# A change to a kernel

A Trainium2 kernel in raw Bass. Each change is traced through the code before it is run; then its result is given, and at the end why.

## The inputs

From the reference program:

~~~python
kernel_name = 'mk_gnn_ffn_d2_gnn_r8_d0b781'
~~~

The reference program's inputs, by name, type and shape:

~~~text
x: float32 [2500, 256]
src: int32 [80000]
dst: int32 [80000]
edge_type_8: int32 [80000]
L0_gnn_basis: float32 [4, 256, 256]
L0_gnn_comp: float32 [8, 4]
L0_gnn_loop_weight: float32 [256, 256]
L0_gnn_bias_param: float32 [256]
L0_ffn_attention_mask: float32 [8, 1, 1, 512]
L0_ffn_wr: float32 [256, 1]
L0_ffn_br: float32 [1]
L0_ffn_w1: float32 [256, 1024]
L0_ffn_b1: float32 [1024]
L0_ffn_w2: float32 [1024, 256]
L0_ffn_b2: float32 [256]
L1_gnn_g0: float32 [256]
L1_gnn_b0: float32 [256]
L1_gnn_W1a: float32 [256, 256]
L1_gnn_b1a: float32 [256]
L1_gnn_g1: float32 [256]
L1_gnn_bt1: float32 [256]
L1_gnn_W1b: float32 [256, 256]
L1_gnn_b1b: float32 [256]
L1_gnn_W2a: float32 [256, 256]
L1_gnn_b2a: float32 [256]
L1_gnn_g2: float32 [256]
L1_gnn_bt2: float32 [256]
L1_gnn_W2b: float32 [256, 256]
L1_gnn_b2b: float32 [256]
L1_ffn_sW1: float32 [256, 256]
L1_ffn_sb1: float32 [256]
L1_ffn_sW2: float32 [256, 128]
L1_ffn_sb2: float32 [128]
L1_ffn_sW3: float32 [128, 256]
L1_ffn_sb3: float32 [256]
L1_ffn_eW1: float32 [4, 256, 128]
L1_ffn_eb1: float32 [4, 128]
L1_ffn_eW2: float32 [4, 128, 64]
L1_ffn_eb2: float32 [4, 64]
L1_ffn_eW3: float32 [4, 64, 256]
L1_ffn_eb3: float32 [4, 256]
L1_ffn_gW: float32 [256, 4]
L1_ffn_gb: float32 [4]
~~~

## The kernel

This version passes the check below. Parts that the changes do not touch are left out, as marked.

~~~python
from contextlib import ExitStack
import concourse.bass as bass
from concourse import mybir
F32 = mybir.dt.float32
BF16 = mybir.dt.bfloat16
I32 = mybir.dt.int32
U16 = mybir.dt.uint16
ALU = mybir.AluOpType
ACT = mybir.ActivationFunctionType
AX = mybir.AxisListType.X
P = 128
N = 2500
D = 256
KD = D // P
E = 80000
TP = 125
NT = N // TP
TG = 4
G = NT // TG
GN = TP * TG
CH = E // P
CJ = CH // TP
U = 4
PRE = U
PAD = PRE + CH + 3 * U
R = 8
NB = 4
H = 1024
HM = H // P
KEEP = 1249
EPS = 1e-5
NE = 4
EH1, EH2 = 128, 64
FAR = 4096.0
PARTS = 3
EXACT = 254.0
AB_ACT, AB_DVE = (0, 2, 4), (1, 3)
AB = 5
TB = 8
M3 = ((7, 5, 6), (2, 3, 4))
BLOCKS = [(0, 8), (8, 16), (16, 20)]
class Count:
    def __init__(self, sem):
        self.sem, self.base, self.k, self.reg, self.per = sem, 0, 0, None, 0
    def step(self, ins):
        ins.then_inc(self.sem, 1)
        self.k += 1
        return self.at(self.k)
    def at(self, k):
        return self.base + k if self.reg is None else self.reg * self.per + (self.base + k)
    def enter(self, reg, per):
        self.base, self.k, self.reg, self.per = self.base + self.k, 0, reg, per
    def leave(self, trips):
        assert self.k == self.per, (self.k, self.per)
        self.base, self.k, self.reg = self.base + trips * self.per, 0, None
def gnn_ffn_kernel(nc, a, out, h_table, x_table):
    with ExitStack() as ctx:
        def sb(name, shape, dt=F32):
            return ctx.enter_context(nc.sbuf_tensor(name, shape, dt))
        def sem(name):
            return ctx.enter_context(nc.semaphore(name))
        bank = [ctx.enter_context(nc.psum_tensor(f"bank{i}", [P, 512], F32)) for i in range(8)]
        bank16 = [b[:, :].bitcast(BF16) for b in bank]
        class Area:
            def __init__(self, name, words):
                self.t, self.words, self.n = sb(name, [P, words]), words, 0
            def take(self, words, parts=P, dt=None):
                v = self.t[0:parts, self.n:self.n + words]
                self.n += words
                assert self.n <= self.words, (self.n, self.words)
                return v if dt is None else v.bitcast(dt)
            def anew(self, at=0):
                self.n = at
                return self
        NH = N // 2
        X = sb("X", [TP, NT, D])
# ... lines 77 to 80 left out
        ident = sb("ident", [P, P])
        ident16 = sb("ident16", [P, P], BF16)
        ones = sb("ones", [P, P])
# ... lines 84 to 88 left out
        tile_lo = sb("tile_lo", [NT, 1])
        tile_hi = sb("tile_hi", [NT, 1])
        earlier = sb("earlier", [TP, TG * NE * NE])
        src_of = sb("src_of", [P, PAD], I32)
        dst_of = sb("dst_of", [P, PAD])
        rng = sb("rng", [1, 3 * NT], I32)
# ... lines 95 to 108 left out
        comp_bc = sb("comp_bc", [P, R * NB])
# ... lines 110 to 112 left out
        cmax = sb("cmax", [TP, 2, CJ])
        lohi = sb("lohi", [NT, 2])
# ... lines 115 to 123 left out
        W0 = adj.take(KD * (R + 1) * D).rearrange("p (k n) -> p k n", k=KD)
        basis = adj.take(NB * KD * D).rearrange("p (b k o) -> p b k o", b=NB, k=KD)
        hst = adj.take(2 * R * D, TP).rearrange("p (u n) -> p u n", u=2)
        pT0 = adj.take(KD * GN).rearrange("p (k n) -> p k n", k=KD)
        edge_i = adj.take(3 * CJ * P, TP, I32).rearrange("p (a n) -> p a n", a=3)
        edge_f = adj.take(3 * CJ * P, TP).rearrange("p (a n) -> p a n", a=3)
        spread = adj.take(2 * CH, TP).rearrange("p (a n) -> p a n", a=2)
        near = adj.take(CH, NT)
        chunk_no = adj.take(CH, NT)
        bias_row = adj.take(D, 1)
        lo_row = adj.take(2 * NT, 1)
# ... lines 135 to 142 left out
        hrow_of = mid.take(PAD, P, I32)
        agg = low.anew().take(NT * D, TP).rearrange("p (t d) -> p t d", t=NT)
        AT = adj.anew().take(NT * NH, TP, BF16).rearrange("p (t n) -> p t n", t=NT)
        at_flat = adj.anew().take(NT * NH, TP, BF16)
        XT = rows.anew().take(KD * N).rearrange("p (k n) -> p k n", k=KD)
        mid.anew()
        WB = mid.take(N)
# ... lines 150 to 158 left out
        Y = rows.anew().take(NT * D, TP).rearrange("p (t d) -> p t d", t=NT)
        Ys = mid.anew().take(PARTS * NT * D // 2, TP, BF16).rearrange("p (t s d) -> p t s d", s=PARTS, t=NT)
        ZT = mid.anew(mid.words - KD * N).take(KD * N).rearrange("p (g k n) -> p g k n", g=G, k=KD)
# ... lines 162 to 186 left out
        sb3_row, gb_row = adj.take(D, 1), adj.take(NE, 1)
        small = adj.take(8 * TG * NE, TP).rearrange("p (i n) -> p i n", i=8)
        pair = adj.take(2 * TG * NE * NE, TP).rearrange("p (i n) -> p i n", i=2)
        ld_edges, ld_x, ld_w0 = sem("ld_edges"), sem("ld_x"), sem("ld_w0")
        ld_small, ld_ffn, ld_gin, ld_moe = sem("ld_small"), sem("ld_ffn"), sem("ld_gin"), sem("ld_moe")
        consts = sem("consts")
        dve_order = sem("dve_order")
        dve_passed, sp_passed, pool_passed = sem("dve_passed"), sem("sp_passed"), sem("pool_passed")
        edges_f, edges_t, edges_ev = sem("edges_f"), sem("edges_t"), sem("edges_ev")
        spread_ok, spread_bc, lohi_ok, lohi_t, rng_ok = (sem(n) for n in (
            "spread_ok", "spread_bc", "lohi_ok", "lohi_t", "rng_ok"))
        ln_var, ln_rstd, ln_nrm, ln_t, ln_ev, ln_kept = (sem(n) for n in (
            "ln_var", "ln_rstd", "ln_nrm", "ln_t", "ln_ev", "ln_kept"))
        w0_ok, h_mm, h_act, h_dve, hst_free, h_stored, table_ok = (sem(n) for n in (
            "w0_ok", "h_mm", "h_act", "h_dve", "hst_free", "h_stored", "table_ok"))
        hst_dma = [sem(f"hst_dma{i}") for i in range(2)]
        used, hot, slot_ok = sem("used"), sem("hot"), sem("slot_ok")
# ... lines 204 to 220 left out
        LN = {"stage0": 0, "stage1": 1, "stage2": 2, "stage3": 3}
        @block.sync
        def _(sp):
            def node_dma(dst, src, lo, hi, s):
                sp.dma_start(dst(0, lo), src(0, lo)).then_inc(s, 16)
                sp.dma_start(dst(lo, hi), src(lo, hi)).then_inc(s, 16)
            for i, name in enumerate(("src", "edge_type_8", "dst")):
                v = a[name].rearrange("(p n) -> p n", p=TP)
                node_dma(lambda l, h: edge_i[l:h, i, :], lambda l, h: v[l:h, :], 112, TP, ld_edges)
            xv = a["x"].rearrange("(t p) d -> p t d", p=TP)
            node_dma(lambda l, h: X[l:h, :, :], lambda l, h: xv[l:h, :, :], 112, TP, ld_x)
            sp.dma_start(basis, a["L0_gnn_basis"].rearrange("b (k p) o -> p b k o", p=P)).then_inc(ld_w0, 16)
            sp.dma_start(W0[:, :, R * D:(R + 1) * D],
                         a["L0_gnn_loop_weight"].rearrange("(k p) o -> p k o", p=P)).then_inc(ld_w0, 16)
            sp.dma_start(comp_bc[:, :], a["L0_gnn_comp"].rearrange("r b -> (r b)").partition_broadcast(P)).then_inc(ld_w0, 16)
            sp.dma_start(bias_row, a["L0_gnn_bias_param"].unsqueeze(0)).then_inc(ld_w0, 16)
            hv = h_table.rearrange("(t p r) o -> t p (r o)", p=TP, r=R)
            with sp.Fori(0, NT // 2) as g:
                for u in range(2):
# ... lines 240 to 243 left out
                    for lo, hi in ((0, 112), (112, TP)):
                        sp.dma_start(hv[bass.ds(g * 2 + u, 1), lo:hi, :].rearrange("a p n -> (a p) n"),
                                     hst[lo:hi, u, :]).then_inc(hst_dma[u], 16)
                    sp.wait_ge(hst_dma[u], g * 32 + 32)
                    sp.sem_inc(hst_free, 1)
# ... lines 249 to 251 left out
            sp.dma_start(w2, a["L0_ffn_w2"].rearrange("(k p) n -> p k n", p=P)).then_inc(ld_ffn, 16)
            sp.dma_start(b2_row, a["L0_ffn_b2"].unsqueeze(0)).then_inc(ld_ffn, 16)
            sp.wait_ge(f2e, 4 + NT)
            for i, name in enumerate(("L1_gnn_W1a", "L1_gnn_W1b", "L1_gnn_W2a", "L1_gnn_W2b")):
# ... lines 256 to 318 left out
            def col(dst, name, **kw):
                pool.dma_start(dst, a[name].rearrange("(m p) -> p m", **kw)).then_inc(ld_small, 16)
# ... lines 321 to 330 left out
            def ln_root(g, ln):
                pool.wait_ge(ln_var, g + (ln * G + 1))
                pool.tensor_tensor(rstd[:, bass.ds(g * TG, TG)], veps[:, :], half[0:TP, 0:TG], ALU.pow).then_inc(ln_rstd, 1)
# ... lines 334 to 385 left out
        def _(dve):
            order = Count(dve_order)
            def link(ins):
                dve.wait_ge(dve_order, order.step(ins))
            dve.wait_ge(ld_edges, 96)
            order.step(nc.vector.tensor_copy(edge_f[:, 0, :], edge_i[:, 0, :]))
            order.step(nc.vector.tensor_copy(edge_f[:, 1, :], edge_i[:, 1, :]))
            link(nc.vector.tensor_copy(edge_f[:, 2, :], edge_i[:, 2, :]))
            nc.vector.scalar_tensor_tensor(out=edge_f[:, 1, :], in0=edge_f[:, 0, :], scalar=float(R),
                                           in1=edge_f[:, 1, :], op0=ALU.mult, op1=ALU.add).then_inc(edges_f, 1)
            targets = edge_f[:, 2, :].rearrange("p (j e) -> p j e", j=CJ)
            order.step(nc.vector.tensor_reduce(cmax[:, 0, :], targets, AX, ALU.max))
            link(nc.vector.tensor_reduce(cmax[:, 1, :], targets, AX, ALU.min))
            dve.wait_ge(consts, 17)
            order.step(nc.vector.tensor_copy(ident16[:, :], ident[:, :]))
            for i in range(2):
                nc.vector.tensor_tensor(
                    spread[:, i, :].rearrange("p (q j) -> p q j", j=CJ),
                    ident[0:TP, 0:TP].unsqueeze(2).to_broadcast([TP, TP, CJ]),
                    cmax[:, i, :].unsqueeze(1).to_broadcast([TP, TP, CJ]), ALU.mult).then_inc(spread_ok, 1)
            for i, dst in enumerate((src_of, hrow_of, dst_of)):
                dve.wait_ge(edges_t, i + 1)
                v = dst[:, PRE:PRE + CH].rearrange("p (q j) -> p j q", j=CJ)
                nc.vector.tensor_copy(v[:, 0:4, :], bank[2 * i][:, 0:4 * TP].rearrange("p (j q) -> p j q", j=4)).then_inc(edges_ev, 1)
                nc.vector.tensor_copy(v[:, 4, :], bank[2 * i + 1][:, 0:TP]).then_inc(edges_ev, 1)
            for i, (limit, op, far, red) in enumerate(((tile_lo, ALU.is_lt, FAR, ALU.min), (tile_hi, ALU.is_ge, -FAR, ALU.max))):
                dve.wait_ge(spread_bc, i + 1)
                for b, lo, hi in ((0, 0, 512), (1, 512, CH)):
                    src = bank[(6, 0)[i] + b][0:NT, 0:hi - lo]
                    link(nc.vector.tensor_scalar(near[:, lo:hi], src, limit[:, :], far, op, ALU.mult))
                link(nc.vector.tensor_tensor(near[:, 0:CH], near[:, 0:CH], chunk_no, ALU.add))
                link(nc.vector.tensor_reduce(lohi[:, i:i + 1], near[:, 0:CH], AX, red))
            link(nc.vector.tensor_scalar(lohi[:, 0:1], lohi[:, 0:1], float(CH - 1), None, ALU.min))
            link(nc.vector.tensor_tensor(lohi[:, 1:2], lohi[:, 1:2], lohi[:, 0:1], ALU.max))
            link(nc.vector.tensor_scalar(lohi[:, 1:2], lohi[:, 1:2], 1.0, None, ALU.add))
            nc.vector.scalar_tensor_tensor(out=lohi[:, 1:2], in0=lohi[:, 0:1], scalar=float(2 * U + 1), in1=lohi[:, 1:2],
                                           op0=ALU.add, op1=ALU.max).then_inc(lohi_ok, 1)
            dve.wait_ge(lohi_t, 1)
            dve.wait_ge(edges_ev, 6)
            link(nc.vector.tensor_copy(lo_row, bank[2][0:1, 0:2 * NT]))
            firsts, ends, skips = (rng[:, i * NT:(i + 1) * NT] for i in range(3))
            link(nc.vector.tensor_tensor(skips, lo_row[:, 0:NT], lo_row[:, NT:2 * NT], ALU.subtract))
            link(nc.vector.tensor_scalar(skips, skips, U - 1, None, ALU.bitwise_and))
            order.step(nc.vector.tensor_scalar(ends, lo_row[:, NT:2 * NT], float(PRE), None, ALU.add))
            link(nc.vector.tensor_scalar(firsts, lo_row[:, 0:NT], float(PRE), None, ALU.add))
            nc.vector.tensor_tensor(firsts, firsts, skips, ALU.subtract).then_inc(rng_ok, 1)
            dve.wait_ge(ld_w0, 64)
            for b in range(NB):
                for r in range(R):
                    w = W0[:, :, r * D:(r + 1) * D]
                    c = comp_bc[:, r * NB + b:r * NB + b + 1]
                    if b == 0:
                        order.step(nc.vector.tensor_scalar(w, basis[:, b, :, :], c, None, ALU.mult))
                    else:
                        dve.wait_ge(dve_order, order.at(order.k - R + 1))
                        order.step(nc.vector.scalar_tensor_tensor(out=w, in0=basis[:, b, :, :], scalar=c, in1=w,
                                                                  op0=ALU.mult, op1=ALU.add))
            dve.wait_ge(dve_order, order.at(order.k))
            dve.sem_inc(w0_ok, 1)
            def mean_of(g, j):
                return means[:, bass.ds(g * TG + j, 1)]
            def layernorm(g, ln):
                for j in range(TG):
                    s = order.step(nc.vector.bn_stats(stats[:, j, :], X[:, bass.ds(g * TG + j, 1), :].rearrange("p a d -> p (a d)")))
                dve.wait_ge(dve_order, s)
                dve.sem_inc(dve_passed, 1)
                for j in range(TG):
                    s = order.step(nc.vector.bn_aggr(mv[:, j, :], stats[:, j, :]))
                dve.wait_ge(dve_order, s)
                nc.vector.tensor_scalar(veps[:, :], mv[:, :, 1], EPS, None, ALU.add).then_inc(ln_var, 1)
                link(nc.vector.tensor_copy(means[:, bass.ds(g * TG, TG)], mv[:, :, 0]))
                dve.wait_ge(ln_rstd, g + (ln * G + 1))
                dve.wait_ge(ln_t, g + (ln * G + 1))
                if ln == 1:
                    dve.wait_ge(ln_kept, g + 1)
                for j in range(TG):
                    nc.vector.tensor_scalar(nrm[:, j, :], X[:, bass.ds(g * TG + j, 1), :].rearrange("p a d -> p (a d)"),
                                            mean_of(g, j), rstd[:, bass.ds(g * TG + j, 1)], ALU.subtract, ALU.mult).then_inc(ln_nrm, 1)
            dve.wait_ge(ld_x, 32)
            LN_STEPS = 2 * TG + 1
            with dve.Fori(0, G) as g:
                order.enter(g, LN_STEPS)
                layernorm(g, 0)
                for j in range(TG):
                    dve.wait_ge(hst_free, g * TG + (j + 1))
                    for b in (2, 3):
                        dve.wait_ge(h_mm, g * (5 * TG) + (5 * j + b + 1))
                        nc.vector.tensor_copy(hst[:, j % 2, b * 512:(b + 1) * 512], bank[2 + b][0:TP, :]).then_inc(h_dve, 1)
                    dve.wait_ge(h_mm, g * (5 * TG) + (5 * j + 5))
                    xt = X[:, bass.ds(g * TG + j, 1), :].rearrange("p a d -> p (a d)")
                    nc.vector.tensor_tensor(xt, xt, bank[6][0:TP, 0:D], ALU.add).then_inc(h_dve, 1)
            order.leave(G)
            made = dve.alloc_register("made")
            dve.reg_mov(made, 0)
            dve.wait_ge(rng_ok, 1)
            def hots(t, col, offset, rows_of=None):
                n = dve.snap(made, min_val=0, max_val=NT * PAD)
                for u in range(U):
# ... lines 484 to 486 left out
                    dve.wait_ge(used, n + (u + 1))
                    nc.vector.tensor_copy(slot[:, u:u + 1], hrow_of[:, bass.ds(c, 1)]).then_inc(slot_ok, 1)
                    targets = node_no[:, bass.ds(t * TP, P)]
                    nc.vector.tensor_scalar(hot16[:, u, :], targets, dst_of[:, bass.ds(c, 1)], None, ALU.is_equal).then_inc(hot, 1)
                    nc.vector.tensor_scalar(hot_src[:, u, :], node_no[:, 0:N], src_of[:, bass.ds(c, 1)], None, ALU.is_equal).then_inc(hot, 1)
                    nc.vector.tensor_scalar(onehot[:, u, :], targets, dst_of[:, bass.ds(c, 1)], None, ALU.is_equal).then_inc(hot, 1)
                dve.reg_add(made, made, U)
            def read_rows(t):
                dve.wait_ge(tile_sum, t + 1)
                dve.wait_ge(at_t, t * len(BLOCKS) + 1)
                dve.wait_ge(over_ok, t + 1)
                for i in AB_DVE:
                    nc.vector.tensor_copy(abf[:, i * GN:(i + 1) * GN], bank[1 + i][0:TP, 0:GN]).then_inc(a_dve, 1)
            def hot_tile(t, before):
                first = dve.value_load(rng[0:1, bass.ds(t, 1)], min_val=1, max_val=PRE + CH - 1)
                end = dve.value_load(rng[0:1, bass.ds(t + NT, 1)], min_val=PRE + 1, max_val=PRE + CH + 2 * U)
                hots(t, first, U - 1, t - 1 if before else None)
                with dve.Fori(first + U, end, U) as c:
                    hots(t, c, 0)
# ... lines 506 to 559 left out
            def first_ffn(g):
                for j in range(TG):
                    dve.wait_ge(f2, g * TG + (2 * (j // 2) + 2))
                    xt = X[:, bass.ds(g * TG + j, 1), :].rearrange("p a d -> p (a d)")
                    s = order.step(nc.vector.scalar_tensor_tensor(
                        out=xt, in0=bank[4 + j // 2][0:TP, j % 2 * D:(j % 2 + 1) * D],
                        scalar=gate_w[:, bass.ds(g * TG + j, 1)], in1=xt, op0=ALU.mult, op1=ALU.add))
                dve.wait_ge(dve_order, s)
                dve.sem_inc(f2e, TG)
                layernorm(g, 2)
            def bn_group(g):
                dve.wait_ge(ln_t, g + (2 * G + 2))
                for k in range(KD):
                    nc.vector.bn_stats(bn_st[:, k, bass.ds(g, 1), :].rearrange("p a s -> p (a s)"),
                                       bank[k][:, 0:GN]).then_inc(ln_ev, 1)
# ... lines 575 to 581 left out
            def bn_affine(i_gamma, i_beta, times):
                for k in range(KD):
                    s = order.step(nc.vector.bn_aggr(bn_mv[:, k, :], bn_st[:, k, :, :].rearrange("p g s -> p (g s)")))
                dve.wait_ge(dve_order, s)
                nc.vector.tensor_scalar(bn_ve[:, :], bn_mv[:, :, 1], EPS, None, ALU.add).then_inc(bn_ve_ok, 1)
                dve.wait_ge(bn_rs_ok, times)
                link(nc.vector.tensor_tensor(bn_sc[:, :], bn_rs[:, :], gin_col[:, i_gamma, :], ALU.mult))
                link(nc.vector.tensor_tensor(bn_ms[:, :], bn_mv[:, :, 0], bn_sc[:, :], ALU.mult))
                link(nc.vector.tensor_tensor(bn_bi[:, :], gin_col[:, i_beta, :], bn_ms[:, :], ALU.subtract))
# ... lines 591 to 598 left out
            def split(g, layer):
                n = 2 * G * layer
                ts = bass.ds(g * TG, TG)
                dve.wait_ge(split_a, g * 2 + (n + 1))
                nc.vector.tensor_tensor(res, Y[:, ts, :], Ys[:, ts, 0, :], ALU.subtract).then_inc(split_d, 1)
                dve.wait_ge(split_d, g * 2 + (n + 1))
                dve.wait_ge(split_a, g * 2 + (n + 2))
                nc.vector.tensor_tensor(Ys[:, ts, 2, :], res, Ys[:, ts, 1, :], ALU.subtract).then_inc(split_d, 1)
# ... lines 607 to 667 left out
            def v3(i):
                return small[:, i, :].rearrange("p (t e) -> p t e", t=TG)
            def over_e(col):
                return col.unsqueeze(2).to_broadcast([TP, TG, NE])
# ... lines 672 to 718 left out
        def _(act):
            def ln_copy(g, ln, dst):
                act.wait_ge(ln_t, g + (ln * G + 2))
                for k in range(KD):
                    nc.scalar.activation(dst(k), bank[k][:, 0:GN], ACT.Copy).then_inc(ln_ev, 1)
            with act.Fori(0, G) as g:
                ln_copy(g, 0, lambda k: pT0[:, k, :])
                for j in range(TG):
                    act.wait_ge(hst_free, g * TG + (j + 1))
                    for b in (0, 1):
                        act.wait_ge(h_mm, g * (5 * TG) + (5 * j + b + 1))
                        nc.scalar.activation(hst[:, j % 2, b * 512:(b + 1) * 512], bank[2 + b][0:TP, :], ACT.Copy).then_inc(h_act, 1)
            act.wait_ge(consts, 17)
            with act.Fori(0, NT) as t:
                act.wait_ge(tile_sum, t + 1)
                act.wait_ge(at_t, t * len(BLOCKS) + 1)
                act.wait_ge(over_ok, t + 1)
                for i in AB_ACT:
                    nc.scalar.activation(abf[:, i * GN:(i + 1) * GN], bank[1 + i][0:TP, 0:GN], ACT.Copy).then_inc(a_act, 1)
                    if i == 0:
                        nc.scalar.activation(agg[:, bass.ds(t, 1), :].rearrange("p a d -> p (a d)"), bank[0][0:TP, 0:D], ACT.Copy).then_inc(tile_read, 1)
                for b, (lo, hi) in enumerate(BLOCKS):
                    act.wait_ge(at_t, t * len(BLOCKS) + (b + 2))
                    nc.scalar.activation(AT[:, lo:hi, bass.ds(t * TP, TP)],
                                         bank16[6 + b % 2][0:TP, :].rearrange("p (s n) -> p s n", n=P)[:, 0:hi - lo, 0:TP],
                                         ACT.Copy).then_inc(at_ev, 1)
                act.wait_ge(a_act, t * 3 + 6)
                act.wait_ge(a_dve, t * 2 + 4)
# ... lines 747 to 761 left out
            def round_rows(g, layer):
                n = 2 * G * layer
                ts = bass.ds(g * TG, TG)
                if layer == 0:
                    act.wait_ge(y_ok, g * TG + TG)
                else:
                    act.wait_ge(c2e, g * TG + (TG + 2))
                nc.scalar.activation(Ys[:, ts, 0, :], Y[:, ts, :], ACT.Copy).then_inc(split_a, 1)
                act.wait_ge(split_d, g * 2 + (n + 1))
                nc.scalar.activation(Ys[:, ts, 1, :], res, ACT.Copy).then_inc(split_a, 1)
# ... lines 772 to 795 left out
                def activate(g):
                    for h in range(2):
                        act.wait_ge(c2, g * TG + (layer * NT + 2 * h + 2))
                        for k in range(KD):
                            half_z = ZT[:, bass.ds(g, 1), k, h * GN // 2:(h + 1) * GN // 2].rearrange("p a n -> p (a n)")
                            nc.scalar.activation(zs[:, h, k, :], half_z, ACT.Relu,
                                                 bias=bn_bi[:, k:k + 1], scale=bn_sc[:, k:k + 1]).then_inc(zs_ok, 1)
# ... lines 803 to 835 left out
        def _(pe):
# ... lines 837 to 858 left out
            pe.sem_inc(ln_t, 1)
            pe.sem_inc(ln_kept, 1)
            pe.sem_inc(wb_ok, 1)
            pe.wait_ge(consts, 17)
            pe.wait_ge(edges_f, 1)
            for i in range(3):
                for j in range(CJ):
                    dst = bank[2 * i + j // 4][:, (j % 4) * TP:(j % 4 + 1) * TP]
                    last = nc.tensor.transpose(dst, edge_f[:, i, j * P:(j + 1) * P], ident[0:TP, 0:TP])
                last.then_inc(edges_t, 1)
            for i in range(2):
                if i:
                    pe.wait_ge(edges_ev, 2)
                pe.wait_ge(spread_ok, i + 1)
                for b, lo, hi in ((0, 0, 512), (1, 512, CH)):
                    last = mm(bank[(6, 0)[i] + b][0:NT, 0:hi - lo], ones[0:TP, 0:NT], spread[:, i, lo:hi], start=True, stop=True)
                last.then_inc(spread_bc, 1)
            pe.wait_ge(lohi_ok, 1)
            pe.wait_ge(edges_ev, 3)
            for i in range(2):
                last = mm(bank[2][0:1, i * NT:(i + 1) * NT], lohi[:, i:i + 1], ident[0:NT, 0:NT], start=True, stop=True)
            last.then_inc(lohi_t, 1)
            pe.wait_ge(rng_ok, 1)
            def ln_transposes(g, ln, ev_before):
                pe.wait_ge(ln_nrm, g * TG + (ln * NT + TG))
                if ev_before is not None:
                    pe.wait_ge(ln_ev, ev_before)
                for k in range(KD):
                    for j in range(TG):
                        last = nc.tensor.transpose(bank[k][:, j * TP:(j + 1) * TP], nrm[:, j, k * P:(k + 1) * P], ident[0:TP, 0:TP])
                last.then_inc(ln_t, 1)
            pe.wait_ge(w0_ok, 1)
            with pe.Fori(0, G) as g:
                ln_transposes(g, 0, None)
                pe.wait_ge(ln_ev, g * KD + KD)
                for j in range(TG):
                    for b in range(5):
                        if b < 2:
                            pe.wait_ge(h_act, g * (2 * TG) + (2 * j + b + 1))
                        else:
                            pe.wait_ge(h_dve, g * (3 * TG) + (3 * j + b - 1))
                        w = 512 if b < 4 else D
                        for k in range(KD):
                            last = mm(bank[2 + b][0:TP, 0:w], pT0[:, k, j * TP:(j + 1) * TP], W0[:, k, b * 512:b * 512 + w],
                                      start=(k == 0), stop=(k == KD - 1 and b < 4))
                        if b == 4:
                            last = mm(bank[2 + b][0:TP, 0:w], ones[0:1, 0:TP], bias_row, start=False, stop=True)
                        last.then_inc(h_mm, 1)
            summed = pe.alloc_register("summed")
            pe.reg_mov(summed, 1)
            landed = pe.alloc_register("landed")
            pe.reg_mov(landed, 16)
            def chunk(t, u, n, l, new=False):
                pe.wait_ge(hot, (n - 1) * 3 + (3 * u + 2))
                for i in range(AB):
# ... lines 914 to 926 left out
            def counters():
                return (pe.snap(summed, min_val=1, max_val=4 * NT * PAD),
                        pe.snap(landed, min_val=16, max_val=4 * 16 * NT * PAD))
            def count_round():
                pe.reg_add(summed, summed, U)
                pe.reg_add(landed, landed, 16)
            def transpose_rows(t, banks):
                pe.wait_ge(a_act, t * 3 + 6)
                pe.wait_ge(a_dve, t * 2 + 4)
                for b in banks:
                    lo, hi = BLOCKS[b]
                    pe.wait_ge(at_ev, t * len(BLOCKS) + (b + 1))
                    for s in range(lo, hi):
                        last = nc.tensor.transpose(bank16[6 + b % 2][0:TP, (s - lo) * P:(s - lo) * P + TP],
                                                   abf[:, s * TP:(s + 1) * TP], ident16[0:TP, 0:TP])
                    last.then_inc(at_t, 1)
# ... lines 943 to 958 left out
                def whole_round():
                    n, l = counters()
                    for u in range(U):
                        chunk(t, u, n, l)
                    count_round()
# ... lines 964 to 1021 left out
                def few_round(new):
                    n = pe.snap(summed, min_val=1, max_val=4 * NT * PAD)
                    l = pe.snap(landed, min_val=16, max_val=4 * 16 * NT * PAD)
                    for u in range(U):
                        pe.wait_ge(few_made, n + u)
                        pe.wait_ge(few_landed[u], l)
                        mm(bank[0][:, 0:D], few_hot[:, u, :], few_msg[:, u, :], start=new and u == 0, stop=True,
                           skip_group_check=True).then_inc(few_used, 1)
                    pe.reg_add(summed, summed, U)
                    pe.reg_add(landed, landed, 16)
# ... lines 1032 to 1136 left out
GATE_STEPS = 15
_INS = ["x", "src", "dst", "edge_type_8", "L0_gnn_basis", "L0_gnn_comp", "L0_gnn_loop_weight", "L0_gnn_bias_param",
# ... lines 1139 to 1143 left out
def kernel(**inputs):
# ... lines 1145 to 1149 left out
    arrays, args = {}, {}
    for name in _INS:
        v = _np.ascontiguousarray(inputs[name])
        arrays[f"in_{name}"] = v
        args[name] = nc.dram_tensor(f"in_{name}", v.shape, _mybir.dt.from_np(v.dtype), kind="ExternalInput").ap()
    out = nc.dram_tensor("out_dram", (N, D), _mybir.dt.float32, kind="ExternalOutput").ap()
    h_table = nc.dram_tensor("h_table", (N * R, D), _mybir.dt.float32, kind="Internal").ap()
    x_table = nc.dram_tensor("x_table", (N, D), _mybir.dt.float32, kind="Internal").ap()
# ... lines 1158 to 1161 left out
~~~

## The check

Each version is built for the chip and then run in the instruction-level simulator with its race detector on. The run must end, and the outputs must be finite and agree with the reference within bounds. A version can fail by a data race, a semaphore race, a deadlock, NaN or inf, wrong values, a read of memory that it has not written, or a refusal by the build. The simulator fills memory that was never written with NaN and refuses most reads of bytes that still belong to an earlier tile.

## Change 1, to the kernel above

~~~diff
--- before.py
+++ after.py
@@ -32,6 +32,8 @@
 NE = 4
 EH1, EH2 = 128, 64
 FAR = 4096.0
+EDGE_BANKS = (7, 0, 7)
+SPREAD_BANKS = (((7, 0), (0, 0)), ((1, 0), (0, P)))
 PARTS = 3
 EXACT = 254.0
 AB_ACT, AB_DVE = (0, 2, 4), (1, 3)
@@ -187,7 +189,7 @@
         sb3_row, gb_row = adj.take(D, 1), adj.take(NE, 1)
         small = adj.take(8 * TG * NE, TP).rearrange("p (i n) -> p i n", i=8)
         pair = adj.take(2 * TG * NE * NE, TP).rearrange("p (i n) -> p i n", i=2)
-        ld_edges, ld_x, ld_w0 = sem("ld_edges"), sem("ld_x"), sem("ld_w0")
+        ld_edges, ld_x0, ld_x, ld_w0 = sem("ld_edges"), sem("ld_x0"), sem("ld_x"), sem("ld_w0")
         ld_small, ld_ffn, ld_gin, ld_moe = sem("ld_small"), sem("ld_ffn"), sem("ld_gin"), sem("ld_moe")
         consts = sem("consts")
         dve_order = sem("dve_order")
@@ -197,6 +199,7 @@
             "spread_ok", "spread_bc", "lohi_ok", "lohi_t", "rng_ok"))
         ln_var, ln_rstd, ln_nrm, ln_t, ln_ev, ln_kept = (sem(n) for n in (
             "ln_var", "ln_rstd", "ln_nrm", "ln_t", "ln_ev", "ln_kept"))
+        early_cols = sem("early_cols")
         w0_ok, h_mm, h_act, h_dve, hst_free, h_stored, table_ok = (sem(n) for n in (
             "w0_ok", "h_mm", "h_act", "h_dve", "hst_free", "h_stored", "table_ok"))
         hst_dma = [sem(f"hst_dma{i}") for i in range(2)]
@@ -224,16 +227,17 @@
             def node_dma(dst, src, lo, hi, s):
                 sp.dma_start(dst(0, lo), src(0, lo)).then_inc(s, 16)
                 sp.dma_start(dst(lo, hi), src(lo, hi)).then_inc(s, 16)
+            xv = a["x"].rearrange("(t p) d -> p t d", p=TP)
+            node_dma(lambda l, h: X[l:h, 0:TG, :], lambda l, h: xv[l:h, 0:TG, :], 112, TP, ld_x0)
+            sp.dma_start(comp_bc[:, :], a["L0_gnn_comp"].rearrange("r b -> (r b)").partition_broadcast(P)).then_inc(ld_w0, 16)
+            sp.dma_start(basis, a["L0_gnn_basis"].rearrange("b (k p) o -> p b k o", p=P)).then_inc(ld_w0, 16)
+            sp.dma_start(W0[:, :, R * D:(R + 1) * D],
+                         a["L0_gnn_loop_weight"].rearrange("(k p) o -> p k o", p=P)).then_inc(ld_w0, 16)
+            sp.dma_start(bias_row, a["L0_gnn_bias_param"].unsqueeze(0)).then_inc(ld_w0, 16)
+            node_dma(lambda l, h: X[l:h, TG:NT, :], lambda l, h: xv[l:h, TG:NT, :], 112, TP, ld_x)
             for i, name in enumerate(("src", "edge_type_8", "dst")):
                 v = a[name].rearrange("(p n) -> p n", p=TP)
                 node_dma(lambda l, h: edge_i[l:h, i, :], lambda l, h: v[l:h, :], 112, TP, ld_edges)
-            xv = a["x"].rearrange("(t p) d -> p t d", p=TP)
-            node_dma(lambda l, h: X[l:h, :, :], lambda l, h: xv[l:h, :, :], 112, TP, ld_x)
-            sp.dma_start(basis, a["L0_gnn_basis"].rearrange("b (k p) o -> p b k o", p=P)).then_inc(ld_w0, 16)
-            sp.dma_start(W0[:, :, R * D:(R + 1) * D],
-                         a["L0_gnn_loop_weight"].rearrange("(k p) o -> p k o", p=P)).then_inc(ld_w0, 16)
-            sp.dma_start(comp_bc[:, :], a["L0_gnn_comp"].rearrange("r b -> (r b)").partition_broadcast(P)).then_inc(ld_w0, 16)
-            sp.dma_start(bias_row, a["L0_gnn_bias_param"].unsqueeze(0)).then_inc(ld_w0, 16)
             hv = h_table.rearrange("(t p r) o -> t p (r o)", p=TP, r=R)
             with sp.Fori(0, NT // 2) as g:
                 for u in range(2):
@@ -387,61 +391,6 @@
             order = Count(dve_order)
             def link(ins):
                 dve.wait_ge(dve_order, order.step(ins))
-            dve.wait_ge(ld_edges, 96)
-            order.step(nc.vector.tensor_copy(edge_f[:, 0, :], edge_i[:, 0, :]))
-            order.step(nc.vector.tensor_copy(edge_f[:, 1, :], edge_i[:, 1, :]))
-            link(nc.vector.tensor_copy(edge_f[:, 2, :], edge_i[:, 2, :]))
-            nc.vector.scalar_tensor_tensor(out=edge_f[:, 1, :], in0=edge_f[:, 0, :], scalar=float(R),
-                                           in1=edge_f[:, 1, :], op0=ALU.mult, op1=ALU.add).then_inc(edges_f, 1)
-            targets = edge_f[:, 2, :].rearrange("p (j e) -> p j e", j=CJ)
-            order.step(nc.vector.tensor_reduce(cmax[:, 0, :], targets, AX, ALU.max))
-            link(nc.vector.tensor_reduce(cmax[:, 1, :], targets, AX, ALU.min))
-            dve.wait_ge(consts, 17)
-            order.step(nc.vector.tensor_copy(ident16[:, :], ident[:, :]))
-            for i in range(2):
-                nc.vector.tensor_tensor(
-                    spread[:, i, :].rearrange("p (q j) -> p q j", j=CJ),
-                    ident[0:TP, 0:TP].unsqueeze(2).to_broadcast([TP, TP, CJ]),
-                    cmax[:, i, :].unsqueeze(1).to_broadcast([TP, TP, CJ]), ALU.mult).then_inc(spread_ok, 1)
-            for i, dst in enumerate((src_of, hrow_of, dst_of)):
-                dve.wait_ge(edges_t, i + 1)
-                v = dst[:, PRE:PRE + CH].rearrange("p (q j) -> p j q", j=CJ)
-                nc.vector.tensor_copy(v[:, 0:4, :], bank[2 * i][:, 0:4 * TP].rearrange("p (j q) -> p j q", j=4)).then_inc(edges_ev, 1)
-                nc.vector.tensor_copy(v[:, 4, :], bank[2 * i + 1][:, 0:TP]).then_inc(edges_ev, 1)
-            for i, (limit, op, far, red) in enumerate(((tile_lo, ALU.is_lt, FAR, ALU.min), (tile_hi, ALU.is_ge, -FAR, ALU.max))):
-                dve.wait_ge(spread_bc, i + 1)
-                for b, lo, hi in ((0, 0, 512), (1, 512, CH)):
-                    src = bank[(6, 0)[i] + b][0:NT, 0:hi - lo]
-                    link(nc.vector.tensor_scalar(near[:, lo:hi], src, limit[:, :], far, op, ALU.mult))
-                link(nc.vector.tensor_tensor(near[:, 0:CH], near[:, 0:CH], chunk_no, ALU.add))
-                link(nc.vector.tensor_reduce(lohi[:, i:i + 1], near[:, 0:CH], AX, red))
-            link(nc.vector.tensor_scalar(lohi[:, 0:1], lohi[:, 0:1], float(CH - 1), None, ALU.min))
-            link(nc.vector.tensor_tensor(lohi[:, 1:2], lohi[:, 1:2], lohi[:, 0:1], ALU.max))
-            link(nc.vector.tensor_scalar(lohi[:, 1:2], lohi[:, 1:2], 1.0, None, ALU.add))
-            nc.vector.scalar_tensor_tensor(out=lohi[:, 1:2], in0=lohi[:, 0:1], scalar=float(2 * U + 1), in1=lohi[:, 1:2],
-                                           op0=ALU.add, op1=ALU.max).then_inc(lohi_ok, 1)
-            dve.wait_ge(lohi_t, 1)
-            dve.wait_ge(edges_ev, 6)
-            link(nc.vector.tensor_copy(lo_row, bank[2][0:1, 0:2 * NT]))
-            firsts, ends, skips = (rng[:, i * NT:(i + 1) * NT] for i in range(3))
-            link(nc.vector.tensor_tensor(skips, lo_row[:, 0:NT], lo_row[:, NT:2 * NT], ALU.subtract))
-            link(nc.vector.tensor_scalar(skips, skips, U - 1, None, ALU.bitwise_and))
-            order.step(nc.vector.tensor_scalar(ends, lo_row[:, NT:2 * NT], float(PRE), None, ALU.add))
-            link(nc.vector.tensor_scalar(firsts, lo_row[:, 0:NT], float(PRE), None, ALU.add))
-            nc.vector.tensor_tensor(firsts, firsts, skips, ALU.subtract).then_inc(rng_ok, 1)
-            dve.wait_ge(ld_w0, 64)
-            for b in range(NB):
-                for r in range(R):
-                    w = W0[:, :, r * D:(r + 1) * D]
-                    c = comp_bc[:, r * NB + b:r * NB + b + 1]
-                    if b == 0:
-                        order.step(nc.vector.tensor_scalar(w, basis[:, b, :, :], c, None, ALU.mult))
-                    else:
-                        dve.wait_ge(dve_order, order.at(order.k - R + 1))
-                        order.step(nc.vector.scalar_tensor_tensor(out=w, in0=basis[:, b, :, :], scalar=c, in1=w,
-                                                                  op0=ALU.mult, op1=ALU.add))
-            dve.wait_ge(dve_order, order.at(order.k))
-            dve.sem_inc(w0_ok, 1)
             def mean_of(g, j):
                 return means[:, bass.ds(g * TG + j, 1)]
             def layernorm(g, ln):
@@ -461,11 +410,69 @@
                 for j in range(TG):
                     nc.vector.tensor_scalar(nrm[:, j, :], X[:, bass.ds(g * TG + j, 1), :].rearrange("p a d -> p (a d)"),
                                             mean_of(g, j), rstd[:, bass.ds(g * TG + j, 1)], ALU.subtract, ALU.mult).then_inc(ln_nrm, 1)
-            dve.wait_ge(ld_x, 32)
             LN_STEPS = 2 * TG + 1
-            with dve.Fori(0, G) as g:
-                order.enter(g, LN_STEPS)
-                layernorm(g, 0)
+            dve.wait_ge(ld_x0, 32)
+            layernorm(0, 0)
+            dve.wait_ge(ld_w0, 64)
+            for r2 in range(0, R, 2):
+                for b in range(NB):
+                    for r in (r2, r2 + 1):
+                        w = W0[:, :, r * D:(r + 1) * D]
+                        c = comp_bc[:, r * NB + b:r * NB + b + 1]
+                        if b == 0:
+                            order.step(nc.vector.tensor_scalar(w, basis[:, b, :, :], c, None, ALU.mult))
+                        else:
+                            dve.wait_ge(dve_order, order.at(order.k - 1))
+                            order.step(nc.vector.scalar_tensor_tensor(out=w, in0=basis[:, b, :, :], scalar=c, in1=w,
+                                                                      op0=ALU.mult, op1=ALU.add))
+                dve.wait_ge(dve_order, order.at(order.k))
+                dve.sem_inc(w0_ok, 1)
+            def prepare_edges():
+                dve.wait_ge(ld_edges, 96)
+                order.step(nc.vector.tensor_copy(edge_f[:, 0, :], edge_i[:, 0, :]))
+                order.step(nc.vector.tensor_copy(edge_f[:, 1, :], edge_i[:, 1, :]))
+                link(nc.vector.tensor_copy(edge_f[:, 2, :], edge_i[:, 2, :]))
+                nc.vector.scalar_tensor_tensor(out=edge_f[:, 1, :], in0=edge_f[:, 0, :], scalar=float(R),
+                                               in1=edge_f[:, 1, :], op0=ALU.mult, op1=ALU.add).then_inc(edges_f, 1)
+                targets = edge_f[:, 2, :].rearrange("p (j e) -> p j e", j=CJ)
+                order.step(nc.vector.tensor_reduce(cmax[:, 0, :], targets, AX, ALU.max))
+                link(nc.vector.tensor_reduce(cmax[:, 1, :], targets, AX, ALU.min))
+                dve.wait_ge(consts, 17)
+                order.step(nc.vector.tensor_copy(ident16[:, :], ident[:, :]))
+                for i in range(2):
+                    nc.vector.tensor_tensor(
+                        spread[:, i, :].rearrange("p (q j) -> p q j", j=CJ),
+                        ident[0:TP, 0:TP].unsqueeze(2).to_broadcast([TP, TP, CJ]),
+                        cmax[:, i, :].unsqueeze(1).to_broadcast([TP, TP, CJ]), ALU.mult).then_inc(spread_ok, 1)
+            def edge_columns(i):
+                dve.wait_ge(edges_t, max(i + 1, 2))
+                dst = (src_of, hrow_of, dst_of)[i]
+                v = dst[:, PRE:PRE + CH].rearrange("p (q j) -> p j q", j=CJ)
+                nc.vector.tensor_copy(v[:, 0:4, :], bank[EDGE_BANKS[i]][:, 0:4 * TP].rearrange("p (j q) -> p j q", j=4)).then_inc(edges_ev, 1)
+                nc.vector.tensor_copy(v[:, 4, :], bank[1][:, i * TP:(i + 1) * TP]).then_inc(edges_ev, 1)
+            def chunk_limits():
+                for i, (limit, op, far, red) in enumerate(((tile_lo, ALU.is_lt, FAR, ALU.min), (tile_hi, ALU.is_ge, -FAR, ALU.max))):
+                    dve.wait_ge(spread_bc, 1)
+                    for (b, at), lo, hi in zip(SPREAD_BANKS[i], (0, 512), (512, CH)):
+                        src = bank[b][0:NT, at:at + hi - lo]
+                        link(nc.vector.tensor_scalar(near[:, lo:hi], src, limit[:, :], far, op, ALU.mult))
+                    link(nc.vector.tensor_tensor(near[:, 0:CH], near[:, 0:CH], chunk_no, ALU.add))
+                    link(nc.vector.tensor_reduce(lohi[:, i:i + 1], near[:, 0:CH], AX, red))
+                link(nc.vector.tensor_scalar(lohi[:, 0:1], lohi[:, 0:1], float(CH - 1), None, ALU.min))
+                link(nc.vector.tensor_tensor(lohi[:, 1:2], lohi[:, 1:2], lohi[:, 0:1], ALU.max))
+                link(nc.vector.tensor_scalar(lohi[:, 1:2], lohi[:, 1:2], 1.0, None, ALU.add))
+                nc.vector.scalar_tensor_tensor(out=lohi[:, 1:2], in0=lohi[:, 0:1], scalar=float(2 * U + 1), in1=lohi[:, 1:2],
+                                               op0=ALU.add, op1=ALU.max).then_inc(lohi_ok, 1)
+            def ranges():
+                dve.wait_ge(lohi_t, 1)
+                link(nc.vector.tensor_copy(lo_row, bank[0][0:1, 0:2 * NT]))
+                firsts, ends, skips = (rng[:, i * NT:(i + 1) * NT] for i in range(3))
+                link(nc.vector.tensor_tensor(skips, lo_row[:, 0:NT], lo_row[:, NT:2 * NT], ALU.subtract))
+                link(nc.vector.tensor_scalar(skips, skips, U - 1, None, ALU.bitwise_and))
+                order.step(nc.vector.tensor_scalar(ends, lo_row[:, NT:2 * NT], float(PRE), None, ALU.add))
+                link(nc.vector.tensor_scalar(firsts, lo_row[:, 0:NT], float(PRE), None, ALU.add))
+                nc.vector.tensor_tensor(firsts, firsts, skips, ALU.subtract).then_inc(rng_ok, 1)
+            def stage0(g, more, after=()):
                 for j in range(TG):
                     dve.wait_ge(hst_free, g * TG + (j + 1))
                     for b in (2, 3):
@@ -474,7 +481,19 @@
                     dve.wait_ge(h_mm, g * (5 * TG) + (5 * j + 5))
                     xt = X[:, bass.ds(g * TG + j, 1), :].rearrange("p a d -> p (a d)")
                     nc.vector.tensor_tensor(xt, xt, bank[6][0:TP, 0:D], ALU.add).then_inc(h_dve, 1)
-            order.leave(G)
+                    if j == 0 and more:
+                        layernorm(g + 1, 0)
+                    for at, step, *args in after:
+                        if at == j:
+                            step(*args)
+            dve.wait_ge(ld_x, 32)
+            stage0(0, True, ((1, prepare_edges),))
+            stage0(1, True, ((0, edge_columns, 0), (0, edge_columns, 1), (1, edge_columns, 2)))
+            with dve.Fori(2, G - 1) as g:
+                order.enter(g - 2, LN_STEPS)
+                stage0(g, True)
+            order.leave(G - 3)
+            stage0(G - 1, False, ((0, chunk_limits), (2, ranges)))
             made = dve.alloc_register("made")
             dve.reg_mov(made, 0)
             dve.wait_ge(rng_ok, 1)
@@ -721,13 +740,30 @@
                 act.wait_ge(ln_t, g + (ln * G + 2))
                 for k in range(KD):
                     nc.scalar.activation(dst(k), bank[k][:, 0:GN], ACT.Copy).then_inc(ln_ev, 1)
-            with act.Fori(0, G) as g:
-                ln_copy(g, 0, lambda k: pT0[:, k, :])
+            EARLY = (TG - 1) * TP
+            def keep_early(g):
+                act.wait_ge(ln_t, g + 2)
+                for k in range(KD):
+                    nc.scalar.activation(pT0[:, k, 0:EARLY], bank[k][:, 0:EARLY], ACT.Copy).then_inc(early_cols, 1)
+            def keep_late(g):
+                for k in range(KD):
+                    nc.scalar.activation(pT0[:, k, EARLY:GN], bank[k][:, EARLY:GN], ACT.Copy).then_inc(ln_ev, 1)
+            keep_early(0)
+            keep_late(0)
+            def stage0(g, more):
                 for j in range(TG):
+                    if j == TG - 1 and more:
+                        keep_early(g + 1)
                     act.wait_ge(hst_free, g * TG + (j + 1))
                     for b in (0, 1):
                         act.wait_ge(h_mm, g * (5 * TG) + (5 * j + b + 1))
                         nc.scalar.activation(hst[:, j % 2, b * 512:(b + 1) * 512], bank[2 + b][0:TP, :], ACT.Copy).then_inc(h_act, 1)
+                if more:
+                    act.wait_ge(h_mm, g * (5 * TG) + 5 * TG)
+                    keep_late(g + 1)
+            with act.Fori(0, G - 1) as g:
+                stage0(g, True)
+            stage0(G - 1, False)
             act.wait_ge(consts, 17)
             with act.Fori(0, NT) as t:
                 act.wait_ge(tile_sum, t + 1)
@@ -859,26 +895,6 @@
             pe.sem_inc(ln_t, 1)
             pe.sem_inc(ln_kept, 1)
             pe.sem_inc(wb_ok, 1)
-            pe.wait_ge(consts, 17)
-            pe.wait_ge(edges_f, 1)
-            for i in range(3):
-                for j in range(CJ):
-                    dst = bank[2 * i + j // 4][:, (j % 4) * TP:(j % 4 + 1) * TP]
-                    last = nc.tensor.transpose(dst, edge_f[:, i, j * P:(j + 1) * P], ident[0:TP, 0:TP])
-                last.then_inc(edges_t, 1)
-            for i in range(2):
-                if i:
-                    pe.wait_ge(edges_ev, 2)
-                pe.wait_ge(spread_ok, i + 1)
-                for b, lo, hi in ((0, 0, 512), (1, 512, CH)):
-                    last = mm(bank[(6, 0)[i] + b][0:NT, 0:hi - lo], ones[0:TP, 0:NT], spread[:, i, lo:hi], start=True, stop=True)
-                last.then_inc(spread_bc, 1)
-            pe.wait_ge(lohi_ok, 1)
-            pe.wait_ge(edges_ev, 3)
-            for i in range(2):
-                last = mm(bank[2][0:1, i * NT:(i + 1) * NT], lohi[:, i:i + 1], ident[0:NT, 0:NT], start=True, stop=True)
-            last.then_inc(lohi_t, 1)
-            pe.wait_ge(rng_ok, 1)
             def ln_transposes(g, ln, ev_before):
                 pe.wait_ge(ln_nrm, g * TG + (ln * NT + TG))
                 if ev_before is not None:
@@ -887,23 +903,60 @@
                     for j in range(TG):
                         last = nc.tensor.transpose(bank[k][:, j * TP:(j + 1) * TP], nrm[:, j, k * P:(k + 1) * P], ident[0:TP, 0:TP])
                 last.then_inc(ln_t, 1)
-            pe.wait_ge(w0_ok, 1)
-            with pe.Fori(0, G) as g:
-                ln_transposes(g, 0, None)
-                pe.wait_ge(ln_ev, g * KD + KD)
+            def edge_columns(i):
+                pe.wait_ge(edges_f, 1)
+                pe.wait_ge(ln_ev, 2 * KD)
+                if i == 2:
+                    pe.wait_ge(edges_ev, 2)
+                for j in range(CJ):
+                    dst = bank[EDGE_BANKS[i]][:, j * TP:(j + 1) * TP] if j < CJ - 1 else bank[1][:, i * TP:(i + 1) * TP]
+                    last = nc.tensor.transpose(dst, edge_f[:, i, j * P:(j + 1) * P], ident[0:TP, 0:TP])
+                last.then_inc(edges_t, 1)
+            def spread_limits():
+                pe.wait_ge(edges_ev, 6)
+                pe.wait_ge(ln_ev, G * KD)
+                pe.wait_ge(spread_ok, 2)
+                for i in range(2):
+                    for (b, at), lo, hi in zip(SPREAD_BANKS[i], (0, 512), (512, CH)):
+                        last = mm(bank[b][0:NT, at:at + hi - lo], ones[0:TP, 0:NT], spread[:, i, lo:hi], start=True, stop=True)
+                last.then_inc(spread_bc, 1)
+            def limits_to_row():
+                pe.wait_ge(lohi_ok, 1)
+                for i in range(2):
+                    last = mm(bank[0][0:1, i * NT:(i + 1) * NT], lohi[:, i:i + 1], ident[0:NT, 0:NT], start=True, stop=True)
+                last.then_inc(lohi_t, 1)
+            def stage0(g, more, after=()):
+                pe.wait_ge(early_cols, g * KD + KD)
                 for j in range(TG):
+                    if j == TG - 1:
+                        pe.wait_ge(ln_ev, g * KD + KD)
+                        if more:
+                            ln_transposes(g + 1, 0, None)
                     for b in range(5):
                         if b < 2:
                             pe.wait_ge(h_act, g * (2 * TG) + (2 * j + b + 1))
                         else:
                             pe.wait_ge(h_dve, g * (3 * TG) + (3 * j + b - 1))
+                        pe.wait_ge(w0_ok, min(b + 1, 4))
                         w = 512 if b < 4 else D
                         for k in range(KD):
-                            last = mm(bank[2 + b][0:TP, 0:w], pT0[:, k, j * TP:(j + 1) * TP], W0[:, k, b * 512:b * 512 + w],
+                            rows_t = pT0[:, k, j * TP:(j + 1) * TP]
+                            last = mm(bank[2 + b][0:TP, 0:w], rows_t, W0[:, k, b * 512:b * 512 + w],
                                       start=(k == 0), stop=(k == KD - 1 and b < 4))
                         if b == 4:
                             last = mm(bank[2 + b][0:TP, 0:w], ones[0:1, 0:TP], bias_row, start=False, stop=True)
                         last.then_inc(h_mm, 1)
+                    for at, step, *args in after:
+                        if at == j:
+                            step(*args)
+            pe.wait_ge(consts, 17)
+            ln_transposes(0, 0, None)
+            stage0(0, True)
+            stage0(1, True, ((0, edge_columns, 0), (0, edge_columns, 1), (1, edge_columns, 2), (1, pe.wait_ge, edges_ev, 6)))
+            with pe.Fori(2, G - 1) as g:
+                stage0(g, True)
+            stage0(G - 1, False, ((0, spread_limits), (2, limits_to_row)))
+            pe.wait_ge(rng_ok, 1)
             summed = pe.alloc_register("summed")
             pe.reg_mov(summed, 1)
             landed = pe.alloc_register("landed")
~~~

### Trace

1. The hunks, in order.
- New constants `EDGE_BANKS = (7, 0, 7)` and `SPREAD_BANKS`, in banks 7, 0, 1.
- New semaphores `ld_x0` and `early_cols`.
- SP: `X` is loaded in two parts, tiles 0:4 on `ld_x0` and tiles 4:20 on `ld_x`. The edge loads move last.
- DVE: the edge prologue and the `W0` build are removed from the front.
- DVE: `layernorm(0, 0)` comes first. `W0` is built in pairs of r, with `w0_ok` counting to 4. The edge work becomes four functions.
- DVE `stage0`: `layernorm(g + 1, 0)` runs after j = 0. Groups 0, 1 and 4 are peeled and `Fori(2, G - 1)` covers the rest.
- ACT: the `pT0` copy is split into `keep_early` (columns 0:375, `early_cols`) and `keep_late` (375:500, `ln_ev`).
- PE: the edge prologue and its waits are removed.
- PE `stage0`: `ln_transposes(g + 1, 0, None)` runs before j = 3, and the edge and spread work goes between tiles.

2. Sizes: NT = 20, G = 5, GN = 500, CH = 625, CJ = 5. Each `node_dma` is two DMAs, so `ld_x0` and `ld_x` end at 32, `ld_w0` at 64, `ld_edges` at 96. Every wait asks for the full count. `layernorm(0, 0)` reads tiles 0 to 3 behind `ld_x0 >= 32`. `layernorm(1, 0)` follows `dve.wait_ge(ld_x, 32)`.

3. The `W0` build. Within a pair the steps are (b0, r2), (b0, r2+1), (b1, r2), and so on. Before step k+1 the wait is `order.at(order.k - 1)`, which is the previous write of the same r. `w0_ok` rises after a wait on the last step of the pair. Block b < 4 of the PE reads columns b·512 to b·512+512, that is r = 2b, 2b+1, and waits `w0_ok >= b + 1`. Block 4 reads the loop weight and `bias_row`, loaded under `ld_w0`, which DVE waited for before the first increment. Covered.

4. Does `layernorm(g + 1)` overwrite `nrm` before the transposes of group g have read it? `ln_t` starts at 1 and transposes(g) raise it to g+2. `dve.wait_ge(ln_t, g + (ln * G + 1))` with g+1 asks for g+2, exactly that. In the loop `order` takes 4 + 4 + 1 = 9 steps a trip, equal to `LN_STEPS`. `order.enter(g - 2, ...)` gives offsets 0 and 9, and `leave(G - 3)` adds two trips. The Pool loop around `ln_root` is left out.

5. `pT0` between ACT writes and PE reads. `keep_early(g + 1)` writes columns 0:375 at ACT j = 3. It waits `ln_t >= g + 3`, raised by transposes issued after the matmuls of j = 0..2. Just before, ACT at j = 2 waited only `h_mm >= 20g + 12`, so the order rests on `ln_t`. The Trainium skill, TensorE: Matmul & The Clock Gate, states that matmuls start and end in program order, so the increment on the last transpose covers those reads. `keep_late(g + 1)` waits `h_mm >= 20g + 20`, the last matmul of j = 3. On the read side PE waits `early_cols >= 2g + 2` before j = 0 and `ln_ev >= 2g + 2` before j = 3. For g = 4 both are 10, which is five pairs of copies.

6. Banks 0 and 1 between transposes(g+1) and the copies of group g. `pe.wait_ge(ln_ev, g * KD + KD)` stands directly before `ln_transposes(g + 1, 0, None)`, and the `early_cols` wait stands at the head of the stage. Both readers are done.

7. Is there a cycle? PE at j = 3 needs `ln_nrm >= 4g + 8`. DVE makes it after j = 0, needing only `h_mm >= 20g + 5` and `ln_t >= g + 2`. ACT's `keep_early(g + 1)` needs the transposes, which need no ACT step past `keep_late(g)`. PE j = 3 b = 0 waits `h_act >= 8g + 7`. In the unchanged formula j = 0, g = 0 waits `h_act >= 1`, which implies a starting credit of 2 (left out), so 8g+7 is the j = 2 copy, issued before `keep_early`. No cycle here.

8. PE `edge_columns` in group 1. After j = 0, i = 0 writes bank 7 [0:500] and bank 1 [0:125]; i = 1 writes bank 0 [0:500] and bank 1 [125:250]. `ln_ev >= 4` puts these after `keep_late(1)`, and `early_cols >= 4` was met at the head. DVE waits `edges_t >= max(i + 1, 2) = 2` for both i = 0 and 1, so its reads of bank 1 follow both PE writes. DVE has already run `layernorm(2, 0)`, needing `ln_t >= 3`, met in group 0.

9. The third call. DVE increments `edges_ev` in this order: 1 = bank 7 read (i = 0), 2 = bank 1 [0:125], 3 = bank 0, 4 = bank 1 [125:250]. PE i = 2 waits `edges_ev >= 2`, then writes bank 7 and bank 1 [250:375]. Bank 7 is free at 1. Can the write to bank 1 overlap DVE's read number 4? The Trainium skill, PSUM — Partial Sum Buffer, warns that disjoint columns of one bank still collide, so the `edges_ev >= 2` wait alone does not suffice.

10. Testing step 9 against the other PE waits. PE's i = 2 runs after the matmuls of g = 1, j = 1. These wait `h_dve >= 12 + 3 + b - 1`, that is 16, 17, 18 for b = 2, 3, 4. With the starting credit of 3 implied by g = 0, j = 0 waiting 1, 2, 3, these are DVE's j = 0 copies and add of group 1. DVE issues them before `layernorm(2, 0)` and before both `edge_columns`. The `h_act` waits, 11 and 12, are ACT's j = 0 copies, tied to `hst_free` of earlier tiles. DVE's j = 1 work, which follows the edge reads, is first awaited by PE at j = 2. The wait `(1, pe.wait_ge, edges_ev, 6)` comes after `edge_columns(2)`. So nothing orders the PE write of bank 1 [250:375] against the DVE read of bank 1 [125:250], both on all 128 partitions.

11. How close in time? PE is likely parked at `edges_ev >= 2`, since DVE first runs a whole layernorm with a round trip through Pool. Then PE issues five transposes, the fifth into bank 1, while DVE copies 500 columns of bank 0 and then reads bank 1. The bytes differ, so a check by address sees nothing and the values stay right in a simulator. A check by bank sees an unordered pair.

12. The rest of the edge work. DVE i = 2 waits `edges_t >= 3`. PE's `edges_ev >= 6` precedes transposes(2) into banks 0 and 1. `spread_limits` waits `ln_ev >= 10`, `spread_ok >= 2`, and writes bank 7 [0:512], bank 0 [0:113], bank 1 [0:512], bank 0 [128:241]. Each is a single matmul with `start=True`, which clears bits and leaves data. DVE reads only after `spread_bc >= 1`, set on the last. `limits_to_row` rewrites bank 0 after `lohi_ok`, which follows the linked reads. `ranges` reads after `lohi_t >= 1`.

13. Removed waits. `dve.wait_ge(edges_ev, 6)` is gone from DVE, but `src_of`, `hrow_of`, `dst_of` reach `hots` through PE's own wait on 6 and the later `h_mm` waits. `consts >= 17` still precedes the first PE transpose. The `adj` edge buffers are taken after `pT0` and `hst` and do not overlap them. Whether reused areas in `hots`, `chunk` and `tile` overlap them is left out.

14. Weighing. The counts agree, no cycle appears, and no read precedes its writer. One unordered pair remains on every schedule: the transpose into `bank[1][:, 250:375]` against the copy from `bank[1][:, 125:250]`, where PE waits for `edges_ev >= 2` and that read is increment 4. It is a conflict of bank, not of bytes. The forecast is a data race reported as a PSUM bank conflict in group 1, with a pass the next most likely result if tracking goes by address.

Verdict before the run: it fails with a data race (chance of passing: 40 in 100).

### Result

The version failed with a data race.

~~~text
PsumBankConflict: PSUM bank conflict (core 0): PE WRITE(bank1) and the earlier DVE READ(bank1) both use PSUM bank 1, partitions 0-31, and nothing orders them: the earlier instruction is DVE instruction #102 and engine PE is only synchronized with DVE instructions through #100.
Prior Instruction I-768 : DVE TensorCopy out=[dt.int32@mid_set+4300:[[7680, 128], [5, 125]]] in=[dt.float32@bank1_set+125:[[512, 128], [1, 125]]]  update:S[edges_ev]++1
Current Instruction I-3722 :  PE Matmult out=[dt.float32@bank1_set+250:[[512, 128], [1, 125]]] in=[dt.float32@ident_set:[[128, 125], [1, 125]], dt.float32@adj_set+15464:[[25000, 125], [1, 128]]] start_tensor_calc=True stop_tensor_calc=True is_transpose=True tile_size=(128, 128) tile_position=(0, 0)  update:S[edges_t]++1
~~~

## Trying a fix

Steps 9 and 10 found it: DVE #102 is the `hrow_of` read of `bank1+125`, increment 4 of `edges_ev`; PE's write at `bank1+250` is ordered only through #100, increment 2. The wait in `edge_columns(2)` must ask for 4.

~~~diff
--- before.py
+++ after.py
@@ -908,5 +908,5 @@
                 pe.wait_ge(ln_ev, 2 * KD)
                 if i == 2:
-                    pe.wait_ge(edges_ev, 2)
+                    pe.wait_ge(edges_ev, 4)
                 for j in range(CJ):
                     dst = bank[EDGE_BANKS[i]][:, j * TP:(j + 1) * TP] if j < CJ - 1 else bank[1][:, i * TP:(i + 1) * TP]
~~~

A wait for 4 covers both DVE reads of bank 1 and both of its partners. No cycle arises: those four copies need only `edges_t >= 2`, raised after PE's j = 0, and `layernorm(2, 0)` needs `ln_t >= 3` from group 0. Increments 5 and 6 follow this wait through `edges_t >= 3`. The other printed uses of banks 0, 1 and 7 appear ordered. The remaining risk is a hidden second fault in left-out lines; a pass is likely. Chance of passing: 88 in 100.

The patched version passed the check.

The run passed: the wait for 4 cures the conflict in the simulator (not run on a chip). It also holds the four transposes into bank 7, which need `edges_ev >= 1`; with the wait for 2 kept before them, a wait for 4 before the fifth transpose would be enough. In the forecast, "need only `edges_t >= 2`" is too narrow: by program order the copies also stand behind `hst_free`, `h_mm` and, in `layernorm(2, 0)`, `ln_rstd`.

## Why change 1 failed

The rule comes from the message and from the Trainium skill, PSUM — Partial Sum Buffer: two engines must be ordered per bank and quadrant, even on disjoint columns. Before the change each i had its own banks, `2 * i` and `2 * i + 1`, so no later edge transpose shared a bank with a pending read. By the same page, overlapping accesses on a chip raise a collision error, and the reader can get wrong values for `hrow_of`.

The trace in hindsight. Steps 9 and 10 decided it, and they hold. Step 7 is false in two clauses. The transposes of group g + 1 stand behind PE's matmuls of j = 1 and 2, whose `h_act` waits ask for ACT copies of group g that are issued after `keep_late(g)`. DVE also waits on `hst_free` and `ln_rstd` before it raises `ln_nrm`. Those ACT copies precede `keep_early(g + 1)`, so they close no cycle.

The doubt of steps 11 and 14, whether the checker tracks by address or by bank, is settled: the message reports a conflict on one bank although the columns are disjoint. Steps 7 and 10 inferred starting credits of 2 and 3 from the printed waits; the increments that give them are in left-out lines. Steps 4 and 13 left the Pool loop and area reuse open. The patched version, which differs in one wait, shows no failure there in the simulator.

To carry over. When a change packs several transposes or matmul outputs into column ranges of one PSUM bank, number the reader's semaphore increments and check that each later PE write is ordered, by its own wait or through others, after every earlier read of that bank and quadrant, and each read likewise after the earlier writes, not only where the columns are the same.
